# A change to a kernel

A Trainium2 kernel in raw Bass. Each change is traced through the code before it is run; then its result is given, and at the end why.

## The inputs

From the reference program:

~~~python
kernel_name = 'mk_decoder_preln_d1_seqx_r4_75b89a'
~~~

The reference program's inputs, by name, type and shape:

~~~text
x: float32 [4, 512, 512]
ctx_1024: float32 [4, 512, 256]
L0_attn_Wq: float32 [512, 2048]
L0_attn_Wk: float32 [512, 128]
L0_attn_Wv: float32 [512, 128]
L0_attn_Wo: float32 [2048, 512]
L0_xattn_in_proj_w: float32 [512, 256]
L0_xattn_conv_w: float32 [512, 1, 4]
L0_xattn_conv_b: float32 [512]
L0_xattn_x_proj_w: float32 [48, 512]
L0_xattn_dt_proj_w: float32 [512, 16]
L0_xattn_dt_proj_b: float32 [512]
L0_xattn_A_log: float32 [512, 16]
L0_xattn_D: float32 [512]
L0_ffn_gate_w: float32 [32, 512]
L0_ffn_gate_bias: float32 [32]
L0_ffn_fc1_w: float32 [256, 512]
L0_ffn_fc2_w: float32 [512, 256]
L0_ffn_w1: float32 [32, 256, 256]
L0_ffn_w2: float32 [32, 256, 256]
L0_ffn_shared_up_w: float32 [1024, 512]
L0_ffn_shared_down_w: float32 [512, 1024]
~~~

## The kernel

This version passes the check below. Parts that the changes do not touch are left out, as marked.

~~~python
from contextlib import ExitStack
import concourse.bass as bass
from concourse import mybir
F32 = mybir.dt.float32
F32R = mybir.dt.float32r
ACT = mybir.ActivationFunctionType
ALU = mybir.AluOpType
AX_X = mybir.AxisListType.X
P = 128
T = 512
HI, LO = 0, 1
XK_KHI, XK_KLO, XK_ROWS = 8, 9, 10
DT, DTU, Y0 = 0, 1, 2
EPS = 1e-5
class Dims:
    def __init__(self, x, ctx_in, wq, wk, in_proj, xproj, dtproj, a_log, w1):
        self.B, _, self.D = x.shape
        self.C = ctx_in.shape[2]
        self.HD = wk.shape[1]
        self.H = wq.shape[1] // self.HD
        self.KT = self.D // P
        self.CT = self.C // P
        self.ST = T // P
        self.R = dtproj.shape[1]
        self.N = a_log.shape[1]
        self.E, self.I, self.L = w1.shape
def split_matmul(pe, out, lhs_hi, lhs_lo, rhs_hi, rhs_lo, start, stop):
    pe.matmul(out, lhs_hi, rhs_hi, start=start, stop=False)
    pe.matmul(out, lhs_hi, rhs_lo, start=False, stop=False)
    return pe.matmul(out, lhs_lo, rhs_hi, start=False, stop=stop)
def split_matmuls(pe, out, lhs, rhs):
    n = len(lhs)
    for k in range(n):
        last = split_matmul(pe, out, *lhs[k], *rhs[k], k == 0, k == n - 1)
    return last
def layer_norm(dve, chain, n0, src, dst, stats, mv, sc, var_ok, std_ok, std_count, done):
    tiles = src.shape[1]
    for s in range(tiles):
        dve.bn_stats(stats[:, s], src[:, s]).then_inc(chain, 1)
    for s in range(tiles):
        dve.wait_ge(chain, n0 + s + 1)
        dve.bn_aggr(mv[:, s], stats[:, s]).then_inc(chain, 1)
    n = n0 + 2 * tiles
    dve.wait_ge(chain, n)
    dve.tensor_scalar(sc[:, 0], mv[:, :, 1], EPS, None, ALU.add).then_inc(var_ok, 1)
    dve.wait_ge(std_ok, std_count)
    dve.reciprocal(sc[:, 2], sc[:, 1]).then_inc(chain, 1)
    dve.wait_ge(chain, n + 1)
    dve.tensor_tensor(sc[:, 3], sc[:, 0], sc[:, 2], ALU.mult).then_inc(chain, 1)
    dve.wait_ge(chain, n + 2)
    dve.tensor_tensor(sc[:, 4], sc[:, 1], sc[:, 3], ALU.add).then_inc(chain, 1)
    dve.wait_ge(chain, n + 3)
    dve.tensor_scalar(sc[:, 3], sc[:, 4], 0.5, None, ALU.mult).then_inc(chain, 1)
    dve.wait_ge(chain, n + 4)
    dve.reciprocal(sc[:, 5], sc[:, 3]).then_inc(chain, 1)
    dve.wait_ge(chain, n + 5)
# ... lines 57 to 63 stand in the diff
        ps = lambda n: ctx.enter_context(nc.psum_tensor(n, [P, T], F32))
        ident = g.ident
        wraw = sb("wraw", [P, KT, HD * 2])
        wk_sp = sb("wk_sp", [P, 2, KT, HD], F32R)
        wv_sp = sb("wv_sp", [P, 2, KT, HD], F32R)
        wi_nat = sb("wi_nat", [P, KT, dm.C])
        wi_t = sb("wi_t", [P, CT, dm.D])
        xp_nat = sb("xp_nat", [R + 2 * N, dm.D])
        xp_t = sb("xp_t", [P, KT, R + 2 * N])
        dp_nat = sb("dp_nat", [P, KT, R])
        dp_t = sb("dp_t", [R, dm.D])
        cw = sb("cw", [P, KT, 4])
        cb = sb("cb", [P, KT])
        db = sb("db", [P, KT])
        dsk = sb("dsk", [P, KT])
        alog = sb("alog", [P, KT, N])
# ... lines 80 to 85 stand in the diff
        mv = sb("mv", [P, ST, 2])
        sc = sb("sc", [P, 6, ST])
        xk = sb("xk", [P, XK_ROWS, T], F32R)
# ... lines 89 to 93 left out
        acc = sb("acc", [P, KT, T])
# ... lines 95 to 100 left out
        mam = sb("mam", [P, 3, KT, T])
        tpx = [ps("tpx0"), ps("tpx1")]
        cps, kps, vps, mps = ps("cps"), ps("kps"), ps("vps"), ps("mps")
# ... lines 104 to 116 stand in the diff
            sp.sem_inc(xk_st, 16)
            sp.sem_inc(v_st, 16)
            sp.sem_inc(mam_st, 16)
            sp.sem_inc(bc_st, 32)
            sp.sem_inc(wq_st, 32)
            sp.dma_start(x_nat[:], x[0].rearrange("(s p) f -> p s f", p=P)).then_inc(x_in, 16)
            sp.dma_start(c_nat[:], ctx_in[0].rearrange("(s p) f -> p s f", p=P)).then_inc(c_in, 16)
            for dst, src in ((wi_nat[:], in_proj.rearrange("(k p) c -> p k c", p=P)), (xp_nat[:], xproj),
                             (dp_nat[:], dtproj.rearrange("(k p) r -> p k r", p=P)),
                             (wraw[:, :, 0:HD], Wk.rearrange("(k p) d -> p k d", p=P)),
                             (wraw[:, :, HD:2 * HD], Wv.rearrange("(k p) d -> p k d", p=P)),
                             (cw[:], conv_w.rearrange("(k p) o j -> p k (o j)", p=P)),
                             (cb[:], conv_b.rearrange("(k p) -> p k", p=P)),
                             (db[:], dt_b.rearrange("(k p) -> p k", p=P)),
# ... lines 131 to 137 stand in the diff
                sp.wait_ge(wq_h, b + 1)
# ... lines 139 to 144 stand in the diff
                sp.wait_ge(k_lo, b + 2)
                sp.dma_start(scr.xk[b], xk[:].bitcast(F32)).then_inc(xk_st, 16)
                sp.wait_ge(xd_ok, b + 1)
                for two in range(2):
                    sp.dma_start(bc_v[b, two], xdbl[R + two * N:R + (two + 1) * N, :]).then_inc(bc_st, 16)
                sp.wait_ge(dtu_ok, b + 2)
                sp.wait_ge(y0_ok, b * 4 + 4)
                sp.dma_start(scr.mam[b], mam[:]).then_inc(mam_st, 16)
            for b in range(B - 1):
                weights(b)
                sp.wait_ge(xn_ok, b * 4 + 4)
                sp.dma_start(x_nat[:], x[b + 1].rearrange("(s p) f -> p s f", p=P)).then_inc(x_in, 16)
                sp.wait_ge(c_ps, b * 2 + 2)
                sp.dma_start(c_nat[:], ctx_in[b + 1].rearrange("(s p) f -> p s f", p=P)).then_inc(c_in, 16)
                stores(b)
# ... lines 160 to 165 stand in the diff
            sp.wait_ge(bc_st, 32 * B + 32)
        @block.gpsimd
        def _(pool):
            pool.sem_inc(cor_ok, 1)
            pool.sem_inc(dt_ok, 1)
            pool.sem_inc(dtu_ok, 1)
            pool.memset(ident[:], 0.0).then_inc(ident0, 1)
            pool.memset(x_pad[:, :, 0:3], 0.0).then_inc(zpad, 1)
            pool.wait_ge(ident0, 1)
            pool.affine_select(out=ident[:], in_=ident[:], compare_op=ALU.not_equal, fill=1.0, base=0,
                               pattern=[[-1, P]], channel_multiplier=1).then_inc(ident1, 1)
# ... lines 177 to 182 stand in the diff
                pool.wait_ge(cor_ok, b + 2)
                pool.wait_ge(mam_st, b * 16 + 16)
                pool.tensor_tensor(mam[:, DT], vraw[:], ew[:], ALU.add).then_inc(dt_ok, 1)
                pool.wait_ge(dt_ok, b + 2)
                pool.wait_ge(u_ok, b * 4 + 4 + 4)
                pool.tensor_tensor(mam[:, DTU], mam[:, DT], u[:], ALU.mult).then_inc(dtu_ok, 1)
        @block.scalar
        def _(act):
# ... lines 191 to 195 left out
            act.copy(wi_t[:, 0], tpx[0][:]).then_inc(w_sb, 1)
            act.wait_ge(w_tp, 2)
            act.copy(wi_t[:, 1], tpx[1][:]).then_inc(w_sb, 1)
            act.wait_ge(w_tp, 3)
            act.copy(xp_t[:], cps[:, 0:KT * (R + 2 * N)]).then_inc(w_sb, 1)
            act.wait_ge(w_tp, 4)
            act.copy(dp_t[:], kps[0:R, :]).then_inc(w_sb, 1)
# ... lines 203 to 208 stand in the diff
                    if k == 0:
                        act.wait_ge(xk_st, b * 16 + 16)
                    act.wait_ge(tpx_ps, b * 4 + k + 1 + 4)
                    act.copy(xk[:, k], tpx[k % 2][:]).then_inc(xk_hi, 1)
                for k in range(CT):
                    act.wait_ge(c_ps, b * 2 + k + 1)
                    act.copy(c_t[:, k], cps[:]).then_inc(ct_ok, 1)
                for e in range(KT):
                    act.wait_ge(x_ps, b * 4 + e + 1)
                    act.wait_ge(conv, b * 16 + 13 + e)
                    act.copy(x_pad[:, e, 3:3 + T], xps[e % 2][:]).then_inc(xpad_ok, 1)
                act.wait_ge(k_ps, b + 1)
                act.copy(xk[:, XK_KHI], kps[:]).then_inc(k_hi, 1)
                act.wait_ge(v_ps, b * 2 + 1)
                act.copy(v_t[:], vps[:]).then_inc(v_sb, 1)
                act.wait_ge(v_ps, b * 2 + 2)
                act.wait_ge(v_st, b * 16 + 16)
                act.copy(v_nat[:], vps[:]).then_inc(v_sb, 1)
                for e in range(KT):
                    if e == 0:
                        act.wait_ge(m_ps, b * 5 + 1)
                        act.wait_ge(dtu_ok, b + 1)
                    act.wait_ge(conv, b * 16 + 12 + e + 1 + 16)
                    act.activation(u[:, e], acc[:, e], ACT.Silu).then_inc(u_ok, 1)
                act.wait_ge(m_ps, b * 5 + 1 + 5)
                act.wait_ge(bc_st, b * 32 + 32)
                act.copy(xdbl[:], mps[0:R + 2 * N, :]).then_inc(xd_ok, 1)
                act.wait_ge(av, b + 1)
                act.activation(ea[:], ea[:], ACT.Exp).then_inc(e_ok, 1)
                act.wait_ge(e_ok, b + 1)
                act.wait_ge(r_ok, b + 1)
                act.activation(el[:], ea[:], ACT.Ln, bias=1.0).then_inc(l_ok, 1)
                act.wait_ge(mam_st, b * 16 + 16)
# ... lines 242 to 304 left out
        def _(pe):
# ... lines 306 to 322 left out
            with pe.Fori(0, B) as b:
# ... lines 324 to 346 left out
                split_matmuls(pe, kps[:], [(wk_sp[:, HI, k], wk_sp[:, LO, k]) for k in range(KT)], rhs).then_inc(k_ps, 1)
                pe.wait_ge(v_sb, b * 2 + 1)
                split_matmuls(pe, vps[:], [(wv_sp[:, HI, k], wv_sp[:, LO, k]) for k in range(KT)], rhs).then_inc(v_ps, 1)
# ... lines 350 to 354 left out
                pe.wait_ge(dv, b * 4 + 1)
# ... lines 356 to 358 left out
                pe.wait_ge(xd_ok, b + 1)
                for e in range(KT):
# ... lines 361 to 728 stand in the diff
    with ExitStack() as ctx:
        sb = lambda n, s, d=F32: ctx.enter_context(nc.sbuf_tensor(n, s, d))
        ident = g.ident
        up_n = sb("up_n", [P, SJ, dm.D])
        dn_n = sb("dn_n", [P, KT, S])
        f1_n = sb("f1_n", [P, LT, dm.D])
        f2_n = sb("f2_n", [P, KT, L])
        gt_n = sb("gt_n", [E, dm.D])
        wps = [ctx.enter_context(nc.psum_tensor(f"wps{i}", [P, T], F32)) for i in range(4)]
        gt_in, f1_in, f2_in, up_in, dn_in, w_ps, w_hi, w_lo = [
            ctx.enter_context(nc.semaphore("w_" + n)) for n in "gt_in f1_in f2_in up_in dn_in w_ps w_hi w_lo".split()]
# ... lines 740 to 781 left out
def gate_route_shared(nc, dm, g, gate_bias, scr):
    B, KT, ST, E, L, S = dm.B, dm.KT, dm.ST, dm.E, dm.L, dm.S
    LT, SJ = L // P, S // P
    G, TOPG, TOPK, ROUTED = 4, 2, 8, 2.5
# ... lines 786 to 788 left out
        sb = lambda n, s, d=F32: ctx.enter_context(nc.sbuf_tensor(n, s, d))
# ... lines 790 to 1030 left out
def routed_experts(nc, dm, g, w1, w2, scr):
    E, I, L, B = dm.E, dm.I, dm.L, dm.B
# ... lines 1033 to 1037 left out
    with ExitStack() as ctx:
        sb = lambda n, s, d=F32: ctx.enter_context(nc.sbuf_tensor(n, s, d))
# ... lines 1040 to 1045 left out
        rc = sb("rc", [P, 2, T])
# ... lines 1047 to 1052 left out
        (wt_ps, w_hi, w_lo, z_ps, r_ok, c_ok, h_ok, hh_ok, hl_ok, y_ps, ye_hi, ye_lo) = [
            ctx.enter_context(nc.semaphore("e_" + n)) for n in names]
# ... lines 1055 to 1183 left out
def routed_output(nc, dm, g, scr, out):
    B, ST, LT = dm.B, dm.ST, dm.L // P
    with ExitStack() as ctx:
        part = ctx.enter_context(nc.sbuf_tensor("part", [P, B, ST, T], F32))
        ops = [ctx.enter_context(nc.psum_tensor(f"o{i}", [P, T], F32)) for i in range(4)]
        o_ps, o_ok, o_st = [ctx.enter_context(nc.semaphore("o_" + n)) for n in "ps ok st".split()]
        p_in = [ctx.enter_context(nc.semaphore(f"o_in{b}")) for b in range(B)]
        block = ctx.enter_context(nc.Block())
        @block.sync
        def _(sp):
            for b in range(B):
                sp.dma_start(part[:, b], scr.part[b]).then_inc(p_in[b], 16)
            for b in range(B):
                sp.wait_ge(o_ok, (b + 1) * ST)
                sp.dma_start(out[b].rearrange("(s p) f -> p s f", p=P), part[:, b]).then_inc(o_st, 16)
            sp.wait_ge(o_st, 16 * B)
        @block.tensor
        def _(pe):
            for n in range(B * ST):
# ... lines 1203 to 1205 left out
                split_matmuls(pe, ops[n % 4][:], [(g.yl[:, HI, l, c], g.yl[:, LO, l, c]) for l in range(LT)],
                              [(g.fc2_t[:, HI, l], g.fc2_t[:, LO, l]) for l in range(LT)]).then_inc(o_ps, 1)
        @block.vector
        def _(dve):
            for n in range(B * ST):
# ... lines 1211 to 1214 left out
                dve.tensor_tensor(part[:, b, s], part[:, b, s], ops[n % 4][:], ALU.add).then_inc(o_ok, 1)
class Held:
    pass
class Scratch:
    pass
def program(nc, a, out):
    dm = Dims(a["x"], a["ctx_1024"], a["L0_attn_Wq"], a["L0_attn_Wk"], a["L0_xattn_in_proj_w"], a["L0_xattn_x_proj_w"],
              a["L0_xattn_dt_proj_w"], a["L0_xattn_A_log"], a["L0_ffn_w1"])
    dm.S = a["L0_ffn_shared_up_w"].shape[0]
# ... lines 1224 to 1229 stand in the diff
    scr.bc = dram("bc", [dm.B, dm.N, 2, T])
    scr.x1 = dram("x1", [dm.B, P, dm.ST, dm.D])
    scr.part = dram("part", [dm.B, P, dm.ST, dm.D])
    scr.cw = dram("cw", [dm.E, dm.B * T])
    scr.y = dram("y", [dm.B, P, dm.KT, T])
    with ExitStack() as ctx:
        g = Held()
# ... lines 1237 to 1245 stand in the diff
        with ExitStack() as shared:
            held = lambda n, s: shared.enter_context(nc.sbuf_tensor(n, s, F32R))
# ... lines 1248 to 1250 left out
            g.dn_t = held("dn_t", [P, 2, dm.S // P, dm.D])
# ... lines 1252 to 1254 left out
        g.yl = ctx.enter_context(nc.sbuf_tensor("yl", [P, 2, dm.L // P, dm.B * T], F32R))
# ... lines 1256 to 1274 left out
~~~

## The check

Each version is built for the chip and then run in the instruction-level simulator with its race detector on. The run must end, and the outputs must be finite and agree with the reference within bounds. A version can fail by a data race, a semaphore race, a deadlock, NaN or inf, wrong values, a read of memory that it has not written, or a refusal by the build. The simulator fills memory that was never written with NaN and refuses most reads of bytes that still belong to an earlier tile. The race detector takes semaphore waits and drains, with what follows from them, as order. Queue order serves between TensorE's matmuls and transposes, except in the row-tile case below; on another engine it does not order a compute instruction's write after an earlier compute instruction's read, whatever the distance. It also counts as data races, when nothing orders them, two engines on one PSUM bank and 32-partition quadrant, reads included; two matmuls from different row tiles of one tiling mode into one bank and quadrant; and two Pool instructions in which different Q7 cores both read or both write the same 16 partitions, the cores being counted from each operand's start partition. A wait on an engine's compute instruction covers its earlier compute instructions. Most reads of SBUF or PSUM bytes last written under another tensor's name are refused, padding included.

## Change 1, to the kernel above

~~~diff
--- before.py
+++ after.py
@@ -57,7 +57,7 @@
     for s in range(tiles):
         done(dve.tensor_scalar(dst[:, s], src[:, s], mv[:, s, 0:1], sc[:, 5, s:s + 1], ALU.subtract, ALU.mult))
     return n + 5
-def prepare(nc, dm, g, x, ctx_in, Wq, Wk, Wv, in_proj, conv_w, conv_b, xproj, dtproj, dt_b, a_log, d_skip, scr):
+def prepare(nc, dm, g, x, ctx_in, Wq, Wk, Wv, Wo, in_proj, conv_w, conv_b, xproj, dtproj, dt_b, a_log, d_skip, scr):
     B, KT, ST, CT, N, R, H, HD = dm.B, dm.KT, dm.ST, dm.CT, dm.N, dm.R, dm.H, dm.HD
     with ExitStack() as ctx:
         sb = lambda n, s, d=F32: ctx.enter_context(nc.sbuf_tensor(n, s, d))
@@ -80,6 +80,8 @@
         wq_in = sb("wq_in", [P, H * HD])
         wq_hi = sb("wq_hi", [P, H * HD], F32R)
         wq_lo = sb("wq_lo", [P, H * HD], F32R)
+        wo_in = sb("wo_in", [P, H // B, dm.D])
+        wo_sp = sb("wo_sp", [P, H // B, 2, dm.D], F32R)
         x_nat = sb("x_nat", [P, ST, T])
         xn = sb("xn", [P, ST, T])
         stats = sb("stats", [P, ST, 6])
@@ -104,13 +106,14 @@
         xps = [ps("xps0"), ps("xps1")]
         names = ("w_in wq_ld wq_h wq_l wq_st ident0 ident1 w_tp w_sb w_spl zpad a_ok x_in c_in xn_ok var_ok "
                  "std_ok tpx_ps xk_hi xk_lo k_ps k_hi k_lo v_ps v_sb c_ps ct_ok x_ps xpad_ok conv u_ok m_ps "
-                 "xd_ok dv av e_ok l_ok w_ok r_ok cor_ok dt_ok dtu_ok y0_ok chain xk_st v_st mam_st bc_st lmin").split()
+                 "xd_ok dv av e_ok l_ok w_ok r_ok cor_ok dt_ok dtu_ok y0_ok chain xk_st v_st mam_st bc_st lmin wo_ld wo_h wo_l wo_st").split()
         (w_in, wq_ld, wq_h, wq_l, wq_st, ident0, ident1, w_tp, w_sb, w_spl, zpad, a_ok, x_in, c_in, xn_ok, var_ok,
          std_ok, tpx_ps, xk_hi, xk_lo, k_ps, k_hi, k_lo, v_ps, v_sb, c_ps, ct_ok, x_ps, xpad_ok, conv, u_ok, m_ps,
          xd_ok, dv, av, e_ok, l_ok, w_ok, r_ok, cor_ok, dt_ok, dtu_ok, y0_ok, chain, xk_st, v_st, mam_st,
-         bc_st, lmin) = [ctx.enter_context(nc.semaphore("p_" + n)) for n in names]
+         bc_st, lmin, wo_ld, wo_h, wo_l, wo_st) = [ctx.enter_context(nc.semaphore("p_" + n)) for n in names]
         block = ctx.enter_context(nc.Block())
         bc_v = scr.bc.rearrange("b n two t -> b two n t")
+        wo_v = scr.wo.rearrange("(b h) p two f -> b p h two f", b=B)
         wq_v = scr.wq.rearrange("h p two k c -> k two p h c")
         @block.sync
         def _(sp):
@@ -131,7 +134,10 @@
                              (dsk[:], d_skip.rearrange("(k p) -> p k", p=P)),
                              (alog[:], a_log.rearrange("(k p) n -> p k n", p=P))):
                 sp.dma_start(dst, src, allow_slow_non_contiguous=True).then_inc(w_in, 16)
+            sp.sem_inc(wo_st, 16)
             def weights(b):
+                sp.wait_ge(wo_st, b * 16 + 16)
+                sp.dma_start(wo_in[:], Wo.rearrange("(b h p) f -> b p h f", p=P, b=B)[b]).then_inc(wo_ld, 16)
                 sp.wait_ge(wq_st, b * 32 + 32)
                 sp.dma_start(wq_in[:], Wq.rearrange("(k p) n -> k p n", p=P)[b]).then_inc(wq_ld, 16)
             def stores(b):
@@ -139,6 +145,8 @@
                 sp.dma_start(wq_v[b, HI], wq_hi[:].bitcast(F32).rearrange("p (h c) -> p h c", c=HD)).then_inc(wq_st, 16)
                 sp.wait_ge(wq_l, b + 1)
                 sp.dma_start(wq_v[b, LO], wq_lo[:].bitcast(F32).rearrange("p (h c) -> p h c", c=HD)).then_inc(wq_st, 16)
+                sp.wait_ge(wo_l, b + 1)
+                sp.dma_start(wo_v[b], wo_sp[:].bitcast(F32)).then_inc(wo_st, 16)
                 sp.wait_ge(v_sb, b * 2 + 3)
                 sp.dma_start(scr.v[b], v_nat[:]).then_inc(v_st, 16)
                 sp.wait_ge(xk_lo, b * 4 + 4 + 2)
@@ -160,6 +168,7 @@
             weights(B - 1)
             stores(B - 1)
             sp.wait_ge(wq_st, 32 * B + 32)
+            sp.wait_ge(wo_st, 16 * B + 16)
             sp.wait_ge(mam_st, 16 * B + 16)
             sp.wait_ge(xk_st, 16 * B + 16)
             sp.wait_ge(v_st, 16 * B + 16)
@@ -177,6 +186,8 @@
             with pool.Fori(0, B) as b:
                 pool.wait_ge(wq_h, b + 1)
                 pool.tensor_tensor(wq_lo[:], wq_in[:], wq_hi[:].bitcast(F32), ALU.subtract).then_inc(wq_l, 1)
+                pool.wait_ge(wo_h, b + 1)
+                pool.tensor_tensor(wo_sp[:, :, LO], wo_in[:], wo_sp[:, :, HI].bitcast(F32), ALU.subtract).then_inc(wo_l, 1)
                 pool.wait_ge(lmin, b + 1)
                 pool.tensor_tensor(ew[:], ea[:], ew[:], ALU.subtract).then_inc(cor_ok, 1)
                 pool.wait_ge(r_ok, b + 2)
@@ -203,6 +214,9 @@
             act.wait_ge(w_in, 160)
             act.activation(alog[:], alog[:], ACT.Exp).then_inc(a_ok, 1)
             with act.Fori(0, B) as b:
+                act.wait_ge(wo_ld, b * 16 + 16)
+                act.wait_ge(wo_st, b * 16 + 16)
+                act.copy(wo_sp[:, :, HI], wo_in[:]).then_inc(wo_h, 1)
                 act.wait_ge(var_ok, b + 1)
                 act.activation(sc[:, 1], sc[:, 0], ACT.Sqrt).then_inc(std_ok, 1)
                 for k in range(KT):
@@ -361,368 +375,353 @@
                     if e:
                         pe.wait_ge(dv, b * 4 + e + 1)
                     pe.matmul(mps[:], dp_t[:, e * P:e * P + P], xdbl[0:R, :], start=True, stop=True).then_inc(m_ps, 1)
-def attention_and_scan(nc, dm, g, x, Wo, scr):
+def attention_and_scan(nc, dm, g, x, scr):
     B, KT, ST, N, H, HD = dm.B, dm.KT, dm.ST, dm.N, dm.H, dm.HD
     GH = 4
+    STEPS = GH * ST
     TPB = H // GH
     TURNS = B * TPB
     NG = N // TPB
     PIECES = NG * KT
     SCALE = float(HD) ** -0.5
-    RING = 4
+    DA, HB, ADD_LAG = 4, 8, 4
+    T_LAG, V_LAG = 5, 6
+    OUT0 = V_LAG
+    PROJECT = {0: [(1, 0)], 1: [(1, 1)], 2: [(1, 2), (1, 3)], 5: [(2, 0), (2, 1)], 6: [(2, 2), (2, 3)],
+               10: [(3, k) for k in range(KT)], 12: [(4, 0)], 13: [(4, 1)], 14: [(4, 2), (4, 3)]}
+    Q_OUT = {3: 1, 7: 2, 11: 3, 15: 4}
+    SCANS = [1, 1, 1, 0, 0, 1, 2, 2, 2, 2, 1, 0, 1, 1, 1, 0]
+    FIRST_SCAN = [sum(SCANS[:i]) for i in range(STEPS + 1)]
     with ExitStack() as ctx:
         sb = lambda n, s, d=F32: ctx.enter_context(nc.sbuf_tensor(n, s, d))
         ps = lambda n: ctx.enter_context(nc.psum_tensor(n, [P, T], F32))
         ident = g.ident
         xk_s = sb("xk_s", [P, 2, XK_ROWS, T], F32R)
         wq_s = sb("wq_s", [P, GH, 2, KT, HD], F32R)
-        wo_s = sb("wo_s", [P, 2, GH, dm.D])
+        wo_s = sb("wo_s", [P, GH, 2, dm.D], F32R)
         v_s = sb("v_s", [P, T])
         q_s = sb("q_s", [P, 2, 2, T], F32R)
         p_s = sb("p_s", [P, 2, ST, T])
         pt_s = sb("pt_s", [P, 2, T])
-        o_s = sb("o_s", [P, GH, T])
-        xa = sb("xa", [P, 2, ST, T])
-        mam_s = sb("mam_s", [P, 2, 3, KT, T])
-        d_a = sb("d_a", [P, RING, T])
-        hb = sb("hb", [P, RING, T])
+        o_s = sb("o_s", [P, GH, 2, T], F32R)
+        xa = sb("xa", [P, ST, T])
+        mam_s = sb("mam_s", [P, 3, KT, T])
+        d_a = sb("d_a", [P, DA, T])
+        hb = sb("hb", [P, HB, T])
         bcs = sb("bcs", [P, 2, 2, T])
-        nmax = sb("nmax", [P, GH * ST])
-        rsum = sb("rsum", [P, GH * ST])
-        rinv = sb("rinv", [P, GH * ST])
+        nmax = sb("nmax", [P, STEPS])
+        rsum = sb("rsum", [P, STEPS])
+        rinv = sb("rinv", [P, STEPS])
         qps, ops = ps("qps"), ps("ops")
         sps = [ps("sps0"), ps("sps1")]
         tps = [ps("tps0"), ps("tps1")]
         ups = [ps("ups0"), ps("ups1")]
-        names = ("xk_in v_in wo_in x_in mam_in q_ps q_hi q_lo s_ps smax p_exp rc p_nrm t_ps pt_sb pv o_sb out_ps acc "
-                 "m_da m_dbu m_scan m_prod m_add x1_st y_st").split()
-        (xk_in, v_in, wo_in, x_in, mam_in, q_ps, q_hi, q_lo, s_ps, smax, p_exp, rc, p_nrm, t_ps, pt_sb, pv, o_sb,
-         out_ps, acc, m_da, m_dbu, m_scan, m_prod, m_add, x1_st, y_st) = [
+        names = ("xk_in wo_in x_in q_ps q_hi q_lo s_ps smax p_exp rc p_nrm t_ps pt_sb pv o_hi o_lo out_ps acc "
+                 "m_da m_dbu m_scan m_prod m_add x1_st").split()
+        (xk_in, wo_in, x_in, q_ps, q_hi, q_lo, s_ps, smax, p_exp, rc, p_nrm, t_ps, pt_sb, pv, o_hi, o_lo,
+         out_ps, acc, m_da, m_dbu, m_scan, m_prod, m_add, x1_st) = [
             ctx.enter_context(nc.semaphore("a_" + n)) for n in names]
-        wq_in = [ctx.enter_context(nc.semaphore(f"a_wq_in{j}")) for j in range(GH)]
-        bc_in = [ctx.enter_context(nc.semaphore(f"a_bc_in{j}")) for j in range(2)]
+        several = lambda n, m: [ctx.enter_context(nc.semaphore(f"a_{n}{j}")) for j in range(m)]
+        wq_in, bc_in, v_in = several("wq_in", GH), several("bc_in", 2), several("v_in", ST)
+        dt_in, y_in, y_st = several("dt_in", KT), several("y_in", KT), several("y_st", KT)
         block = ctx.enter_context(nc.Block())
-        PLAN = [2, 5, 3, 3, 3]
-        FIRST = [sum(PLAN[:i]) for i in range(5)]
-        def part(i):
-            return range(FIRST[i], FIRST[i] + PLAN[i])
         @block.sync
         def _(sp):
             def load_xk(b):
                 sp.dma_start(xk_s[:, b % 2].bitcast(F32), scr.xk[b]).then_inc(xk_in, 16)
             def load_wq(G):
                 sp.dma_start(wq_s[:, G % GH].bitcast(F32), scr.wq[G % H]).then_inc(wq_in[G % GH], 16)
+            def load_wo(it):
+                h0 = it % TPB * GH
+                sp.dma_start(wo_s[:].bitcast(F32), scr.wo[h0:h0 + GH].rearrange("h p two f -> p h two f"))\
+                    .then_inc(wo_in, 16)
             def load_bc(n):
                 sp.dma_start(bcs[:, n % 2], scr.bc[n // N, n % N].rearrange("(o t) c -> o t c", o=1)
                              .to_broadcast([P, 2, T])).then_inc(bc_in[n % 2], 16)
-            def load_mam(b):
-                sp.dma_start(mam_s[:, b % 2], scr.mam[b]).then_inc(mam_in, 16)
-            def load_x(b):
-                sp.dma_start(xa[:, b % 2], x[b].rearrange("(s p) f -> p s f", p=P)).then_inc(x_in, 16)
-            def load_wo(it):
-                h0 = it % TPB * GH
-                sp.dma_start(wo_s[:, it % 2], Wo[h0 * HD:(h0 + GH) * HD, :].rearrange("(h p) f -> p h f", p=P))\
-                    .then_inc(wo_in, 16)
+            def load_dt(b, k):
+                sp.dma_start(mam_s[:, DT:DTU + 1, k], scr.mam[b, :, DT:DTU + 1, k]).then_inc(dt_in[k], 16)
+            def load_y(b, k):
+                sp.dma_start(mam_s[:, Y0, k], scr.mam[b, :, Y0, k]).then_inc(y_in[k], 16)
+            def store_y(b, k):
+                sp.dma_start(scr.y[b, :, k], mam_s[:, Y0, k]).then_inc(y_st[k], 16)
+            def load_v(b, t):
+                sp.dma_start(v_s[:, t * P:t * P + P], scr.v[b, :, t * P:t * P + P]).then_inc(v_in[t], 16)
             load_wq(0)
             load_xk(0)
             load_bc(0)
-            load_mam(0)
-            for G in range(1, GH):
+            for k in range(KT):
+                load_dt(0, k)
+            load_wq(1)
+            load_bc(1)
+            for k in range(KT):
+                load_y(0, k)
+            for G in range(2, GH):
                 load_wq(G)
-            load_bc(1)
-            sp.dma_start(v_s[:], scr.v[0]).then_inc(v_in, 16)
-            load_x(0)
+            for t in range(ST):
+                load_v(0, t)
+            sp.wait_ge(q_ps, 1)
+            load_wq(GH)
+            load_wo(0)
+            sp.dma_start(xa[:], x[0].rearrange("(s p) f -> p s f", p=P)).then_inc(x_in, 16)
             for it in range(TURNS):
+                b = it // TPB
+                new = it % TPB == 0
                 for j in range(GH):
                     G = it * GH + j
+                    if new and j == 0 and b:
+                        for k in range(KT):
+                            sp.wait_ge(m_add, it * PIECES - KT + k + 1 + HB)
+                            load_dt(b, k)
+                            store_y(b - 1, k)
+                        for k in range(KT):
+                            sp.wait_ge(y_st[k], 16 * b)
+                            load_y(b, k)
                     if 2 <= G + 1 < TURNS * NG:
                         sp.wait_ge(m_prod, G * KT)
                         load_bc(G + 1)
-                    if G + GH < B * H:
-                        sp.wait_ge(q_ps, G + 1)
-                        load_wq(G + GH)
-                    if j == 0 and it:
-                        sp.wait_ge(pv, G * ST + 2)
-                        sp.dma_start(v_s[:], scr.v[it // TPB]).then_inc(v_in, 16)
-                    b = it // TPB
-                    if j == 1:
-                        if it >= 2:
-                            sp.wait_ge(out_ps, (it - 1) * ST + 4)
-                            sp.wait_ge(wo_in, it * 16)
+                    if G + 1 + GH < B * H:
+                        sp.wait_ge(q_ps, G + 2)
+                        load_wq(G + 1 + GH)
+                    if new and j == 1:
+                        if b:
+                            for t in range(ST):
+                                sp.wait_ge(pv, it * STEPS - ST + t + 1 + 2)
+                                load_v(b, t)
+                        if b + 1 < B:
+                            if b:
+                                sp.wait_ge(s_ps, it * STEPS + 8)
+                                sp.wait_ge(xk_in, 16 * (b + 1))
+                            load_xk(b + 1)
+                    if j == 2 and it:
+                        sp.wait_ge(out_ps, it * ST + 4)
                         load_wo(it)
-                    if it % TPB == 0 and j == 1 and b + 1 < B:
-                        if b:
-                            sp.wait_ge(s_ps, it * GH * ST + 8)
-                            sp.wait_ge(xk_in, 16 * (b + 1))
-                        load_xk(b + 1)
-                    if it % TPB == 0 and j == 2 and b:
+                    if j == 3 and new and b:
                         sp.wait_ge(acc, it * ST + 2)
-                        sp.dma_start(scr.x1[b - 1], xa[:, (b - 1) % 2]).then_inc(x1_st, 16)
-                        sp.wait_ge(m_add, it * PIECES + 4)
-                        sp.dma_start(scr.y[b - 1], mam_s[:, (b - 1) % 2, Y0]).then_inc(y_st, 16)
-                    if it % TPB == 0 and j == 3 and b + 1 < B:
-                        if b:
-                            sp.wait_ge(x1_st, 16 * b)
-                            sp.wait_ge(x_in, 16 * (b + 1))
-                        load_x(b + 1)
-                        if b:
-                            sp.wait_ge(y_st, 16 * b)
-                            sp.wait_ge(mam_in, 16 * (b + 1))
-                        load_mam(b + 1)
-            sp.wait_ge(m_add, TURNS * PIECES + 4)
-            sp.dma_start(scr.y[B - 1], mam_s[:, (B - 1) % 2, Y0]).then_inc(y_st, 16)
+                        sp.dma_start(scr.x1[b - 1], xa[:]).then_inc(x1_st, 16)
+                        sp.wait_ge(x1_st, 16 * b)
+                        sp.dma_start(xa[:], x[b].rearrange("(s p) f -> p s f", p=P)).then_inc(x_in, 16)
+            for k in range(KT):
+                sp.wait_ge(m_add, TURNS * PIECES - KT + k + 1 + HB)
+                store_y(B - 1, k)
             sp.wait_ge(acc, TURNS * ST + 2)
-            sp.dma_start(scr.x1[B - 1], xa[:, (B - 1) % 2]).then_inc(x1_st, 16)
+            sp.dma_start(scr.x1[B - 1], xa[:]).then_inc(x1_st, 16)
             sp.wait_ge(x1_st, 16 * B)
-            sp.wait_ge(y_st, 16 * B)
+            for k in range(KT):
+                sp.wait_ge(y_st[k], 16 * B)
+        class Turn:
+            def __init__(self, it, g4, g16, first=False, final=False, tail=False):
+                self.it, self.g4, self.g16, self.first, self.final, self.tail = it, g4, g16, first, final, tail
+            def has(self, i):
+                return not (self.first and i < 0) and not (self.tail and i >= 0) and not (self.final and i >= STEPS)
         def turns(eng, body):
-            body(0, 0, 0, 0, 0, True, False)
-            with eng.Fori(1, TURNS) as it:
-                body(it, eng.snap(it * GH), eng.snap(it * PIECES), eng.snap(it // TPB % 2),
-                     eng.snap((it - 1) // TPB % 2), False, False)
-            body(TURNS, TURNS * GH, TURNS * PIECES, 0, (TURNS - 1) // TPB % 2, False, True)
+            body(Turn(0, 0, 0, first=True))
+            with eng.Fori(1, TURNS - 1) as it:
+                body(Turn(it, eng.snap(it * GH), eng.snap(it * STEPS)))
+            body(Turn(TURNS - 1, (TURNS - 1) * GH, (TURNS - 1) * STEPS, final=True))
+            body(Turn(TURNS, TURNS * GH, TURNS * STEPS, tail=True))
         @block.tensor
         def _(pe):
             pe.sem_inc(s_ps, 8)
             pe.sem_inc(t_ps, 8)
             pe.sem_inc(pv, 2)
             pe.sem_inc(out_ps, 4)
-            def project(it, g4, slot, j):
-                pe.wait_ge(wq_in[j], it * 16 + 16)
-                pe.wait_ge(q_lo, g4 + (j + 1))
-                if j == 0:
-                    pe.wait_ge(xk_in, it // TPB * 16 + 16)
-                split_matmuls(pe, qps[:], [(wq_s[:, j, HI, k], wq_s[:, j, LO, k]) for k in range(KT)],
-                              [(xk_s[:, slot, k], xk_s[:, slot, 4 + k]) for k in range(KT)]).then_inc(q_ps, 1)
-            def scores(g4, g16, slot, j, s):
-                i = j * ST + s
+            def project(u, slot, j, k):
+                if k == 0:
+                    pe.wait_ge(wq_in[j % GH], (u.it + j // GH) * 16 + 16)
+                    pe.wait_ge(q_lo, u.g4 + (j + 1))
+                last = split_matmul(pe, qps[:], wq_s[:, j % GH, HI, k], wq_s[:, j % GH, LO, k], xk_s[:, slot, k],
+                                    xk_s[:, slot, 4 + k], k == 0, k == KT - 1)
+                if k == KT - 1:
+                    last.then_inc(q_ps, 1)
+            def scores(u, slot, i):
+                j, s = divmod(i, ST)
                 if s == 0:
-                    pe.wait_ge(q_lo, g4 + (j + 2))
-                pe.wait_ge(p_exp, g16 + (i + 1))
+                    pe.wait_ge(q_lo, u.g4 + (j + 2))
+                pe.wait_ge(p_exp, u.g16 + (i + 1))
                 c = slice(s * P, s * P + P)
                 split_matmul(pe, sps[s % 2][:], q_s[:, j % 2, HI, c], q_s[:, j % 2, LO, c], xk_s[:, slot, XK_KHI],
                              xk_s[:, slot, XK_KLO], True, True).then_inc(s_ps, 1)
-            def transpose(g16, j, t):
-                i = j * ST + t
+            def transpose(u, i):
+                j, t = i // ST, i % ST
                 if t == 0:
-                    pe.wait_ge(p_nrm, g16 + (j * ST + ST))
-                pe.wait_ge(pt_sb, g16 + (i + 1))
+                    pe.wait_ge(p_nrm, u.g16 + (i + ST))
+                pe.wait_ge(pt_sb, u.g16 + (i + 1))
                 for s in range(ST):
                     last = pe.transpose(tps[t % 2][:, s * P:s * P + P], p_s[:, j % 2, s, t * P:t * P + P], ident[:])
                 last.then_inc(t_ps, 1)
-            def values(it, g4, g16, j, t):
-                i = j * ST + t
+            def values(u, i):
+                j, t = i // ST, i % ST
+                if j % GH == 0:
+                    pe.wait_ge(v_in[t], (u.it + j // GH) // TPB * 16 + 16)
                 if t == 0:
-                    if j == 0:
-                        pe.wait_ge(v_in, it * 16 + 16)
-                    pe.wait_ge(o_sb, g4 + (j + 1))
-                pe.wait_ge(pt_sb, g16 + (i + 3))
+                    pe.wait_ge(o_lo, u.g4 + (j + 1))
+                pe.wait_ge(pt_sb, u.g16 + (i + 3))
                 pe.matmul(ops[:], v_s[:, t * P:t * P + P], pt_s[:, t % 2], start=t == 0, stop=t == ST - 1)\
                     .then_inc(pv, 1)
-            def output(it, g4, g16, s):
+            def output(u, s):
                 if s == 0:
-                    pe.wait_ge(o_sb, g4 + 1)
-                    pe.wait_ge(wo_in, it * 16)
-                pe.wait_ge(acc, g4 + (s - ST + 1))
-                for h in range(GH):
-                    last = pe.matmul(ups[s % 2][:], o_s[:, h, s * P:s * P + P], wo_s[:, (it - 1) % 2, h],
-                                     start=h == 0, stop=h == GH - 1)
-                last.then_inc(out_ps, 1)
-            def body(it, g4, g16, slot, prev, first, last):
-                if not last:
-                    project(it, g4, slot, 0)
-                if not first:
-                    for t in range(ST):
-                        transpose(g16, -1, t)
-                        if t:
-                            values(it, g4, g16, -1, t - 1)
-                    values(it, g4, g16, -1, ST - 1)
-                if not last:
-                    project(it, g4, slot, 1)
-                for s in range(ST):
-                    if not last:
-                        scores(g4, g16, slot, 0, s)
-                    if not first:
-                        output(it, g4, g16, s)
-                if last:
-                    return
-                for j in range(1, GH):
-                    for s in range(ST):
-                        scores(g4, g16, slot, j, s)
-                        transpose(g16, j - 1, s)
-                        if s:
-                            values(it, g4, g16, j - 1, s - 1)
-                    values(it, g4, g16, j - 1, ST - 1)
-                    if j + 1 < GH:
-                        project(it, g4, slot, j + 1)
+                    pe.wait_ge(o_lo, u.g4 + 1)
+                    pe.wait_ge(wo_in, u.it * 16)
+                pe.wait_ge(acc, u.g4 + (s - ST + 1))
+                c = slice(s * P, s * P + P)
+                split_matmuls(pe, ups[s % 2][:], [(o_s[:, h, HI, c], o_s[:, h, LO, c]) for h in range(GH)],
+                              [(wo_s[:, h, HI], wo_s[:, h, LO]) for h in range(GH)]).then_inc(out_ps, 1)
+            def body(u):
+                if u.first:
+                    pe.wait_ge(xk_in, 16)
+                    for k in range(KT):
+                        project(u, 0, 0, k)
+                if not u.tail:
+                    slot = u.it // TPB % 2
+                    slot = slot if u.first or u.final else pe.snap(slot)
+                    after = (u.it + 1) // TPB % 2
+                    after = after if u.first or u.final else pe.snap(after)
+                for i in range(STEPS):
+                    if u.has(i):
+                        scores(u, slot, i)
+                    if u.has(i - T_LAG):
+                        transpose(u, i - T_LAG)
+                    for j, k in PROJECT.get(i, ()):
+                        if u.has(j * ST) and not u.tail:
+                            if j == GH and k == 0:
+                                pe.wait_ge(xk_in, (u.it + 1) // TPB * 16 + 16)
+                            project(u, after if j == GH else slot, j, k)
+                    if u.has(i - V_LAG):
+                        values(u, i - V_LAG)
+                    if not u.first and OUT0 <= i < OUT0 + ST:
+                        output(u, i - OUT0)
             turns(pe, body)
         @block.scalar
         def _(act):
             act.sem_inc(p_exp, 2)
             act.sem_inc(pt_sb, 2)
-            act.sem_inc(o_sb, 1)
-            def q_high(g4, g16, j):
-                act.wait_ge(q_ps, g4 + (j + 1))
-                act.wait_ge(s_ps, g16 + (j * ST + 4))
+            def q_high(u, j):
+                act.wait_ge(q_ps, u.g4 + (j + 1))
+                act.wait_ge(s_ps, u.g16 + (j * ST + 4))
                 act.activation(q_s[:, j % 2, HI], qps[:], ACT.Copy, scale=SCALE).then_inc(q_hi, 1)
-            def exps(g16, j, s):
-                i = j * ST + s
+            def exps(u, i):
+                j, s = divmod(i, ST)
                 if s == 0:
-                    act.wait_ge(t_ps, g16 + (j * ST + 4))
-                act.wait_ge(smax, g16 + (i + 1))
+                    act.wait_ge(t_ps, u.g16 + (i + 4))
+                act.wait_ge(smax, u.g16 + (i + 1))
                 act.activation(p_s[:, j % 2, s], sps[s % 2][:], ACT.Exp, bias=nmax[:, i:i + 1],
                                accum_out=rsum[:, i:i + 1]).then_inc(p_exp, 1)
-            def pt_out(g16, j, t):
-                i = j * ST + t
-                act.wait_ge(t_ps, g16 + (i + 1 + 8))
-                act.wait_ge(pv, g16 + (i + 1))
-                act.copy(pt_s[:, t % 2], tps[t % 2][:]).then_inc(pt_sb, 1)
-            def o_out(g4, g16, j):
-                if j == 0:
-                    act.wait_ge(out_ps, g4 + 4)
-                act.wait_ge(pv, g16 + (j * ST + ST + 2))
-                act.copy(o_s[:, j % GH], ops[:]).then_inc(o_sb, 1)
-            def decay(it, g16, slot, k):
-                if k == 0:
-                    act.wait_ge(mam_in, it // TPB * 16 + 16)
-                act.wait_ge(m_scan, g16 + (k + 1))
-                n = it % TPB * NG + k // KT
-                act.activation(d_a[:, k % RING], mam_s[:, slot, DT, k % KT], ACT.Exp,
+            def pt_out(u, i):
+                act.wait_ge(t_ps, u.g16 + (i + 1 + 8))
+                act.wait_ge(pv, u.g16 + (i + 1))
+                act.copy(pt_s[:, i % 2], tps[i % 2][:]).then_inc(pt_sb, 1)
+            def o_high(u, j):
+                act.wait_ge(out_ps, u.g4 + j // GH * ST + 4)
+                act.wait_ge(pv, u.g16 + (j * ST + ST + 2))
+                act.copy(o_s[:, j % GH, HI], ops[:]).then_inc(o_hi, 1)
+            def decay(u, k):
+                if k < KT:
+                    act.wait_ge(dt_in[k], u.it // TPB * 16 + 16)
+                act.wait_ge(m_scan, u.g16 + (k + 1))
+                n = u.it % TPB * NG + k // KT
+                act.activation(d_a[:, k % DA], mam_s[:, DT, k % KT], ACT.Exp,
                                scale=g.a_neg[:, n, k % KT:k % KT + 1]).then_inc(m_da, 1)
-            def body(it, g4, g16, slot, prev, first, last):
-                pieces = [iter(part(i)) if not last else iter(()) for i in range(5)]
-                def decays(i, n=1):
-                    for k in range(n):
-                        m = next(pieces[i], None)
-                        if m is not None:
-                            decay(it, g16, slot, m)
-                if not last:
-                    q_high(g4, g16, 0)
-                if not first:
-                    for t in range(ST):
-                        pt_out(g16, -1, t)
-                        if t % 2 == 0:
-                            decays(0)
-                    o_out(g4, g16, -1)
-                decays(0, 9)
-                if last:
-                    return
-                q_high(g4, g16, 1)
-                decays(1)
-                for s in range(ST):
-                    exps(g16, 0, s)
-                    decays(1)
-                for j in range(1, GH):
-                    for s in range(ST):
-                        pt_out(g16, j - 1, s)
-                        exps(g16, j, s)
-                        decays(1 + j)
-                    o_out(g4, g16, j - 1)
-                    if j + 1 < GH:
-                        q_high(g4, g16, j + 1)
+            def body(u):
+                if u.first:
+                    q_high(u, 0)
+                for i in range(STEPS):
+                    if i in Q_OUT and not u.tail and u.has(Q_OUT[i] * ST):
+                        q_high(u, Q_OUT[i])
+                    if i % ST == V_LAG % ST and u.has(i - V_LAG - ST):
+                        o_high(u, (i - V_LAG - ST) // ST)
+                    if not u.tail:
+                        for k in range(FIRST_SCAN[i], FIRST_SCAN[i + 1]):
+                            decay(u, k)
+                        exps(u, i)
+                    if u.has(i - T_LAG):
+                        pt_out(u, i - T_LAG)
             turns(act, body)
         @block.vector
         def _(dve):
             dve.sem_inc(q_lo, 1)
+            dve.sem_inc(o_lo, 1)
             dve.sem_inc(acc, 2)
-            dve.sem_inc(m_scan, 4)
-            def q_low(g4, j):
-                dve.wait_ge(q_hi, g4 + (j + 1))
+            dve.sem_inc(m_scan, DA)
+            def q_low(u, j):
+                dve.wait_ge(q_hi, u.g4 + (j + 1))
                 dve.scalar_tensor_tensor(q_s[:, j % 2, LO], qps[:], SCALE, q_s[:, j % 2, HI].bitcast(F32),
                                          ALU.mult, ALU.subtract).then_inc(q_lo, 1)
-            def row_max(g16, j, s):
-                i = j * ST + s
-                dve.wait_ge(s_ps, g16 + (i + 1 + 8))
-                dve.tensor_reduce(nmax[:, i:i + 1], sps[s % 2][:], axis=AX_X, op=ALU.max, negate=True).then_inc(smax, 1)
-            def normalise(g16, j, s):
-                i = j * ST + s
-                dve.wait_ge(p_exp, g16 + (i + 1 + 2))
-                dve.reciprocal(rinv[:, i:i + 1], rsum[:, i:i + 1]).then_inc(rc, 1)
-                dve.wait_ge(rc, g16 + (i + 1))
-                dve.tensor_scalar(p_s[:, j % 2, s], p_s[:, j % 2, s], rinv[:, i:i + 1], None, ALU.mult)\
-                    .then_inc(p_nrm, 1)
-            def add_out(it, g4, prev, s):
+            def row_max(u, i):
+                dve.wait_ge(s_ps, u.g16 + (i + 1 + 8))
+                dve.tensor_reduce(nmax[:, i:i + 1], sps[i % 2][:], axis=AX_X, op=ALU.max, negate=True).then_inc(smax, 1)
+            def normalise(u, i):
+                s = i % ST
+                dve.wait_ge(p_exp, u.g16 + (i + 1 + 2))
+                dve.reciprocal(rinv[:, i % STEPS:i % STEPS + 1], rsum[:, i % STEPS:i % STEPS + 1]).then_inc(rc, 1)
+                dve.wait_ge(rc, u.g16 + (i + 1))
+                dve.tensor_scalar(p_s[:, i // ST % 2, s], p_s[:, i // ST % 2, s], rinv[:, i % STEPS:i % STEPS + 1], None,
+                                  ALU.mult).then_inc(p_nrm, 1)
+            def o_low(u, j):
+                dve.wait_ge(o_hi, u.g4 + (j + 1))
+                dve.tensor_tensor(o_s[:, j % GH, LO], ops[:], o_s[:, j % GH, HI].bitcast(F32), ALU.subtract)\
+                    .then_inc(o_lo, 1)
+            def add_out(u, s):
                 if s == 0:
-                    dve.wait_ge(x_in, (it - 1) // TPB * 16 + 16)
-                dve.wait_ge(out_ps, g4 + (s + 1))
-                dve.wait_ge(acc, g4 + (s - ST + 2))
-                dve.tensor_tensor(xa[:, prev, s], ups[s % 2][:], xa[:, prev, s], ALU.add).then_inc(acc, 1)
-            def scan(g16, k):
-                dve.wait_ge(m_da, g16 + (k + 1))
-                dve.wait_ge(m_dbu, g16 + (k + 1))
-                dve.tensor_tensor_scan(hb[:, k % RING], d_a[:, k % RING], hb[:, k % RING], 0.0, ALU.mult, ALU.add)\
+                    dve.wait_ge(x_in, (u.it - 1) // TPB * 16 + 16)
+                dve.wait_ge(out_ps, u.g4 + (s + 1))
+                dve.wait_ge(acc, u.g4 + (s - ST + 2))
+                dve.tensor_tensor(xa[:, s], ups[s % 2][:], xa[:, s], ALU.add).then_inc(acc, 1)
+            def scan(u, k):
+                dve.wait_ge(m_da, u.g16 + (k + 1))
+                dve.wait_ge(m_dbu, u.g16 + (k + 1))
+                dve.tensor_tensor_scan(hb[:, k % HB], d_a[:, k % DA], hb[:, k % HB], 0.0, ALU.mult, ALU.add)\
                     .then_inc(m_scan, 1)
-            def times_c(g16, k):
-                dve.wait_ge(m_scan, g16 + (k + 1 + 4))
-                dve.tensor_tensor(hb[:, k % RING], hb[:, k % RING], bcs[:, k // KT % 2, 1], ALU.mult).then_inc(m_prod, 1)
-            def body(it, g4, g16, slot, prev, first, last):
-                pieces = [iter(part(i)) if not last else iter(()) for i in range(5)]
-                def scans(i, n=1):
-                    for k in range(n):
-                        m = next(pieces[i], None)
-                        if m is not None:
-                            scan(g16, m)
-                            if m or not first:
-                                times_c(g16, m - 1)
-                if not last:
-                    q_low(g4, 0)
-                scans(0, 9)
-                if last:
-                    times_c(g16, -1)
-                else:
-                    q_low(g4, 1)
-                scans(1)
-                for s in range(ST):
-                    if not last:
-                        row_max(g16, 0, s)
-                    scans(1)
-                    if not last and s:
-                        normalise(g16, 0, s - 1)
-                    if not first:
-                        add_out(it, g4, prev, s)
-                if last:
-                    return
-                normalise(g16, 0, ST - 1)
-                for j in range(1, GH):
-                    for s in range(ST):
-                        row_max(g16, j, s)
-                        scans(1 + j)
-                        if s:
-                            normalise(g16, j, s - 1)
-                    normalise(g16, j, ST - 1)
-                    if j + 1 < GH:
-                        q_low(g4, j + 1)
+            def times_c(u, k):
+                dve.wait_ge(m_scan, u.g16 + (k + 1 + DA))
+                dve.tensor_tensor(hb[:, k % HB], hb[:, k % HB], bcs[:, k // KT % 2, 1], ALU.mult).then_inc(m_prod, 1)
+            def body(u):
+                if u.first:
+                    q_low(u, 0)
+                if u.tail:
+                    normalise(u, -1)
+                    times_c(u, -1)
+                for i in range(STEPS):
+                    if i in Q_OUT and not u.tail and u.has(Q_OUT[i] * ST):
+                        q_low(u, Q_OUT[i])
+                    if not u.tail:
+                        row_max(u, i)
+                    if i % ST == V_LAG % ST and u.has(i - V_LAG - ST):
+                        o_low(u, (i - V_LAG - ST) // ST)
+                    if not u.tail:
+                        if u.has(i - 1):
+                            normalise(u, i - 1)
+                        for k in range(FIRST_SCAN[i], FIRST_SCAN[i + 1]):
+                            scan(u, k)
+                            if u.has(k - 1):
+                                times_c(u, k - 1)
+                    if not u.first and OUT0 <= i < OUT0 + ST:
+                        add_out(u, i - OUT0)
             turns(dve, body)
         @block.gpsimd
         def _(pool):
-            pool.sem_inc(m_add, 4)
-            def dbu(it, g16, slot, k):
-                if k == 0:
-                    pool.wait_ge(mam_in, it // TPB * 16 + 16)
+            pool.sem_inc(m_add, HB)
+            def dbu(u, k):
                 n = k // KT
+                if k < KT:
+                    pool.wait_ge(dt_in[k], u.it // TPB * 16 + 16)
                 if k % KT == 0:
-                    pool.wait_ge(bc_in[n % 2], it * (NG // 2 * 16) + (n // 2 + 1) * 16)
-                pool.wait_ge(m_add, g16 + (k + 1))
-                pool.tensor_tensor(hb[:, k % RING], mam_s[:, slot, DTU, k % KT], bcs[:, n % 2, 0], ALU.mult)\
-                    .then_inc(m_dbu, 1)
-            def add_y(g16, slot, k):
-                pool.wait_ge(m_prod, g16 + (k + 1))
-                pool.wait_ge(m_add, g16 + (k + 1))
-                y = mam_s[:, slot, Y0, k % KT]
-                pool.tensor_tensor(y, y, hb[:, k % RING], ALU.add).then_inc(m_add, 1)
-            def body(it, g4, g16, slot, prev, first, last):
-                for k in range(PIECES if not last else 2):
-                    if not last:
-                        dbu(it, g16, slot, k)
-                    if k >= 2:
-                        add_y(g16, slot, k - 2)
-                    elif not first:
-                        add_y(g16, prev, k - 2)
-            for b in range(B):
-                body(b * TPB, b * H, b * TPB * PIECES, b % 2, (b - 1) % 2, b == 0, False)
-                with pool.Fori(b * TPB + 1, (b + 1) * TPB) as it:
-                    body(it, None, pool.snap(it * PIECES), b % 2, b % 2, False, False)
-            body(TURNS, None, TURNS * PIECES, 0, (B - 1) % 2, False, True)
+                    pool.wait_ge(bc_in[n % 2], u.it * (NG // 2 * 16) + (n // 2 + 1) * 16)
+                pool.wait_ge(m_add, u.g16 + (k + 1))
+                pool.tensor_tensor(hb[:, k % HB], mam_s[:, DTU, k % KT], bcs[:, n % 2, 0], ALU.mult).then_inc(m_dbu, 1)
+            def add_y(u, k):
+                if 0 <= k < KT:
+                    pool.wait_ge(y_in[k], u.it // TPB * 16 + 16)
+                pool.wait_ge(m_prod, u.g16 + (k + 1))
+                pool.wait_ge(m_add, u.g16 + (k - KT + 1 + HB))
+                y = mam_s[:, Y0, k % KT]
+                pool.tensor_tensor(y, y, hb[:, k % HB], ALU.add).then_inc(m_add, 1)
+            def body(u):
+                for k in range(PIECES):
+                    if u.has(k):
+                        dbu(u, k)
+                    if u.has(k - ADD_LAG):
+                        add_y(u, k - ADD_LAG)
+            turns(pool, body)
 def transposed_weights(nc, dm, g, gate_w, fc1_w, fc2_w, up_w, down_w):
     KT, E, L, S = dm.KT, dm.E, dm.L, dm.S
     LT, SJ = L // P, S // P
@@ -1224,6 +1223,7 @@
     scr = Scratch()
     dram = lambda n, s, d=F32: nc.dram_tensor("s_" + n, s, d, kind="Internal").ap()
     scr.wq = dram("wq", [dm.H, P, 2, dm.KT, dm.HD])
+    scr.wo = dram("wo", [dm.H, P, 2, dm.D])
     scr.xk = dram("xk", [dm.B, P, XK_ROWS, T])
     scr.v = dram("v", [dm.B, P, T])
     scr.mam = dram("mam", [dm.B, P, 3, dm.KT, T])
@@ -1237,9 +1237,10 @@
         g.ident = ctx.enter_context(nc.sbuf_tensor("ident", [P, P], F32))
         g.a_neg = ctx.enter_context(nc.sbuf_tensor("a_neg", [P, dm.N, dm.KT], F32))
         prepare(nc, dm, g, a["x"], a["ctx_1024"], a["L0_attn_Wq"], a["L0_attn_Wk"], a["L0_attn_Wv"],
+                a["L0_attn_Wo"],
                 a["L0_xattn_in_proj_w"], a["L0_xattn_conv_w"], a["L0_xattn_conv_b"], a["L0_xattn_x_proj_w"],
                 a["L0_xattn_dt_proj_w"], a["L0_xattn_dt_proj_b"], a["L0_xattn_A_log"], a["L0_xattn_D"], scr)
-        attention_and_scan(nc, dm, g, a["x"], a["L0_attn_Wo"], scr)
+        attention_and_scan(nc, dm, g, a["x"], scr)
         held = lambda n, s: ctx.enter_context(nc.sbuf_tensor(n, s, F32R))
         g.fc2_t = held("fc2_t", [P, 2, dm.L // P, dm.D])
         g.xl = held("xl", [P, 2, dm.L // P, dm.B * T])
~~~

### Trace

1. Hunks in order.
- `prepare` gains `Wo`; new SBUF `wo_in` [128,4,512] and `wo_sp` [128,4,2,512]; semaphores `wo_ld wo_h wo_l wo_st`; view `wo_v` on DRAM `scr.wo`.
- SP loads and stores Wo per batch and waits for it at the end; Pool makes the LO half; Act makes the HI half.
- `attention_and_scan` is rewritten: `wo_s` is split and single-buffered, `o_s` is split, `xa` and `mam_s` have one slot, `hb` has 8 slots, lags 5 and 6. `mam` loads go per k (`dt_in`, `y_in`, `y_st`), `v` loads per t. Turns are first, Fori, final, tail. Pool uses `ADD_LAG` 4.
- `scr.wo` is allocated and the calls pass the new arguments.

2. Shapes. `wi_t[:, 0]`, `wi_t[:, 1]` give CT=2. `weights(b)` indexes the k axis of Wq over all b, and the counts `b * 4 + 4` give KT=4, hence B=4. `SCANS` sums to 1+1+1+0+0+1+2+2+2+2+1+0+1+1+1+0 = 16, which matches PIECES=16. STEPS=16. With four heads per slice H=16, so TPB=4, TURNS=16, NG=4.

3. Can `wo_sp` be overwritten while the store reads it? Act at trip b waits `wo_st >= b*16+16`; the seed is 16 and store b-1 adds 16, so the store has landed. Pool writes LO after `wo_h`, so it inherits that. The store waits `wo_l >= b+1`. `weights(b)` waits the same `wo_st` before refilling `wo_in`, whose two readers precede the store. Only one DMA on `wo_ld` or `wo_st` is ever in flight. Trips 0, 1 and 3 agree. The F32 DMA goes through `bitcast`, and Pool touches only SBUF. Ordered.

4. Is space a refusal? In `prepare` 24 KiB is added, but lines 89-93 and 95-100 are left out, so the total cannot be formed. In attention the sum is 40+16+16+2+8+16+4+16+8+24+8+16+8 = 182 KiB plus small items, within about 208. PSUM is `qps, ops` and six more: 8 banks.

5. Projection and scores. Turn 0: project(0) waits `q_lo >= 1` (seed 1), `q_high(0)` waits `q_ps >= 1` and `s_ps >= 4` (seed 8), `q_low` brings `q_lo` to 2, and scores(0) waits `q_lo >= 2`. Project(4) at step 12 waits `q_lo >= g4+5`, given by `q_low(3)` at step 11. Reuse of `q_s[j%2]`: scores of j-2 end at count 4j+4, exactly the wait in `q_high`. The final turn skips j=4 by `has(16)`. The indices agree.

6. Softmax, transposes and values. `exps(i)` with s=0 waits `t_ps >= g16+i+4`, the count after transpose(i-5); PE issues that at step i after scores(i), so the chain advances. `pt_out(i)` waits `pv >= i+1`, which is values(i-2) with seed 2. `o_high(j)` at step 4j+10 follows values(4j+3) at step 4j+9; `o_low` follows `o_hi`; values(4j+4) waits `o_lo >= g4+j+1`. The bank `ops` passes PE, Act, DVE, PE in order.

7. Is single-buffered `wo_s` safe? `load_wo(it)` waits `out_ps >= it*ST+4`, the count after turn it's outputs (seed 4, four per turn from turn 1). Output waits `wo_in >= it*16`. For `xa`, the store waits `acc >= it*ST+2` and the reload waits `x1_st`. Both rings close on those lines.

8. The scan ring inside a batch. `dbu(k)` waits `m_add >= g16+k+1`: with the seed of 8 this is add k-8, the previous user of `hb[k%8]`. `decay` waits `m_scan >= k+1` with seed 4 and four `d_a` slots. `load_bc(G+1)` waits `m_prod >= G*KT`. Turns 0 to 3 run.

9. The batch change at it=4, b=1. `mam_s` now has one slot, so SP must reload DT/DTU for the new batch. Question: can the condition for that reload be met before Pool needs the data? SP, at j=0:
`sp.wait_ge(m_add, it * PIECES - KT + k + 1 + HB)` then `load_dt(b, k)`.
With k=0 this is 64-4+0+1+8 = 69.

10. Count of `m_add` when Pool enters turn 4. The seed is `pool.sem_inc(m_add, HB)` = 8. In turn 0, `add_y(k - 4)` runs only for k=4..15 (`has` rejects negatives when first): 12 increments. Turns 1, 2 and 3 run k=0..15 with indices -4..11: 16 each, 48. Total 8+12+48 = 68. The 69th comes from `add_y(u, -4)` in turn 4.

11. The Pool body in turn 4, k=0:
`if u.has(k): dbu(u, k)` comes first, and only then `if u.has(k - ADD_LAG): add_y(...)`. `dbu(u, 0)` has k < KT, so it executes `pool.wait_ge(dt_in[0], u.it // TPB * 16 + 16)` = 32. `dt_in[0]` holds 16 from `load_dt(0, 0)`. The only other issuer of `load_dt` is the SP line of step 9, which waits for 69.
So Pool waits on `dt_in[0] >= 32`, which needs SP, and SP waits on `m_add >= 69`, which needs the `add_y(-4)` queued behind Pool's wait.

12. Could another path break the cycle? `m_add` is incremented only by the seed and `add_y`, both on Pool. `dt_in` is incremented only by `load_dt`. Does turn 4 lie in a different unrolling? `turns(pool, body)` puts it=4 inside `Fori(1, 15)` with the same body and `u.it // TPB` = 1, so the wait is 32. The order of the two calls is fixed in the queue. The count does not depend on the shapes either: before any turn, `m_add` is it*PIECES-4+8, one below the k=0 threshold it*PIECES-3+8. B above 1 suffices, and the cycle closes on every schedule.

13. Do the others free it? Act's `decay(u, 0)` in turn 4 also waits `dt_in[0] >= 32` and stops at step 0, before `exps`; PE and DVE stall after it. SP stays in the j=0 block and issues nothing further. All engines block.

14. Is a race met earlier, in turns 0 to 3? `xk_in` is shared, but `load_xk(1)` follows `sp.wait_ge(q_ps, 1)`, which follows PE's wait for 16. `wq_in[j]` has one load in flight, since `load_wq(G+5)` waits `q_ps >= G+2`. `v_in`, `dt_in` and `y_in` each have a semaphore per piece. `add_y` waits `m_add` for the add four earlier on the same Y0 row. Nothing unordered appears.

15. Weighing. The prepare changes and the rings within a batch hold. The certain fault is the circular wait at the first batch change: Pool's `dt_in[0]` wait stands ahead of the `add_y(-4)` that SP requires before `load_dt(1, 0)`. The forecast is a hang at turn 4, with no earlier data race seen.

Verdict before the run: it deadlocks (chance of passing: 3 in 100).

### Result

The version deadlocked.

~~~text
DeadlockException: Deadlock detected!
simulate(): machine quiescent with 9 timeline(s) still parked — deadlock:
  Core 0: PL waits for SP, SP waits for PL.
  The program has branches, so an instruction said to be still to come may never run.
  Core 0: PL is stuck at I-7046 (FusedRegOps, just before kernel.py:710): a_dt_in0 (Sem187) is 16 and must be >= 32. SP I-801 (DMACopy, kernel.py:442) would add 16, but SP is stuck at it; 2 more instructions would add to it.
  Core 0: SP is stuck at I-801 (DMACopy, kernel.py:442): a_m_add (Sem175) is 68 and must be >= 69. PL I-3660 (TensorTensor, kernel.py:717) adds 1 on each pass of its loop, and PL is stuck in that loop at I-7046; 35 more instructions would add to it.
  Core 0: DVE is stuck at I-3058 (EventSemaphore, just before kernel.py:672): a_m_da (Sem171) is 64 and must be >= 65. ACT I-2390 (Activation, kernel.py:622) adds 1 on each pass of its loop, and ACT is stuck in that loop at I-7025; 31 more instructions would add to it.
  Core 0: PE is stuck at I-1446 (Matmult, kernel.py:559): a_pt_sb (Sem165) is 61 and must be >= 62. ACT I-2400 (TensorCopy, kernel.py:612) adds 1 on each pass of its loop, and ACT is stuck in that loop at I-7025; 36 more instructions would add to it.
  Core 0: ACT is stuck at I-7025 (FusedRegOps, just before kernel.py:622): a_dt_in0 (Sem187) is 16 and must be >= 32. SP I-801 (DMACopy, kernel.py:442) would add 16, but SP is stuck at it; 2 more instructions would add to it.
~~~

## Why change 1 failed

Another version passed the same check. Against the failing version:

~~~diff
--- before.py
+++ after.py
@@ -33,6 +33,9 @@
     for k in range(n):
         last = split_matmul(pe, out, *lhs[k], *rhs[k], k == 0, k == n - 1)
     return last
+def free_semaphores(nc, sems):
+    nc.clear_and_free_semaphores(sems)
+    nc.all_engine_barrier()
 def layer_norm(dve, chain, n0, src, dst, stats, mv, sc, var_ok, std_ok, std_count, done):
     tiles = src.shape[1]
     for s in range(tiles):
@@ -110,7 +113,8 @@
         (w_in, wq_ld, wq_h, wq_l, wq_st, ident0, ident1, w_tp, w_sb, w_spl, zpad, a_ok, x_in, c_in, xn_ok, var_ok,
          std_ok, tpx_ps, xk_hi, xk_lo, k_ps, k_hi, k_lo, v_ps, v_sb, c_ps, ct_ok, x_ps, xpad_ok, conv, u_ok, m_ps,
          xd_ok, dv, av, e_ok, l_ok, w_ok, r_ok, cor_ok, dt_ok, dtu_ok, y0_ok, chain, xk_st, v_st, mam_st,
-         bc_st, lmin, wo_ld, wo_h, wo_l, wo_st) = [ctx.enter_context(nc.semaphore("p_" + n)) for n in names]
+         bc_st, lmin, wo_ld, wo_h, wo_l, wo_st) = sems = [nc.alloc_semaphore("p_" + n) for n in names]
+        ctx.callback(free_semaphores, nc, sems)
         block = ctx.enter_context(nc.Block())
         bc_v = scr.bc.rearrange("b n two t -> b two n t")
         wo_v = scr.wo.rearrange("(b h) p two f -> b p h two f", b=B)
@@ -470,8 +474,10 @@
                     G = it * GH + j
                     if new and j == 0 and b:
                         for k in range(KT):
+                            sp.wait_ge(m_scan, it * PIECES - KT + k + 1 + DA)
+                            load_dt(b, k)
+                        for k in range(KT):
                             sp.wait_ge(m_add, it * PIECES - KT + k + 1 + HB)
-                            load_dt(b, k)
                             store_y(b - 1, k)
                         for k in range(KT):
                             sp.wait_ge(y_st[k], 16 * b)
~~~

The message names a circular wait between Pool and SP at the first batch change, `it` = 4.
- **SP:** it runs `sp.wait_ge(m_add, it * PIECES - KT + k + 1 + HB)` before `load_dt(b, k)`. For k = 0 that is 64-4+0+1+8 = 69.
- **Pool:** `add_y` lags by `ADD_LAG` = 4, so turns 0 to 3 give 12+16+16+16 = 60 increments on a seed of 8, which is 68. The 69th is `add_y(u, -4)`. It is queued behind `dbu(u, 0)`, which waits for `dt_in[0]` to reach 32, and only SP's blocked load can supply that.

Act's `decay` waits for the same load, so DVE and PE stall.

The repair issues `load_dt` after `sp.wait_ge(m_scan, it * PIECES - KT + k + 1 + DA)`, which is 65 to 68. DVE reaches 4+64 = 68 within turn 3. Scan 60 waited on `m_da` and `m_dbu`, so both readers of the k = 0 DT/DTU slice are done. `store_y` keeps the `m_add` wait, which Pool can now meet. This is a cure. The other hunks change only how `prepare` allocates and frees its semaphores; they touch neither wait of the cycle.

The deciding rule comes from the code: a wait must not need an increment queued behind an instruction that needs what the waiter issues only after that wait. A chip would hang too; the Trainium skill's page on debugging hangs lists unsatisfiable semaphore waits as a cause.

The trace in hindsight. Steps 9 to 11 decided it. Their 69, 68, 32 and 16 agree with the message, and step 13's stall of Act agrees as well.

Step 6 is false where it says "values(4j+4) waits `o_lo >= g4+j+1`". Those values belong to head j+1, so the wait is `u.g4 + (j + 2)`. With the seed of 1, `o_low(j)` supplies exactly that, so its conclusion stands.

Step 12 is false where it says that the count does not depend on the shapes. The threshold contains `KT`, and it stands one above the count only because `KT` equals `ADD_LAG`, 4. For the shapes of this run the cycle stands.

Step 2 took sixteen heads on an assumption ("With four heads per slice"). The reported threshold of 69 fits `it * PIECES` = 64. Step 4 left the space in `prepare` open because lines are left out; the build did produce a program, which settles that.

To carry over. When a double-buffered tile becomes single-buffered and its consumer lags, compute the reload's semaphore threshold at the batch change. Check that the increment meeting it is not queued behind an instruction that waits for that reload.
